# A change to a kernel

A Trainium2 kernel in raw Bass. Each change is traced through the code before it is run; then its result is given, and at the end why.

## The inputs

From the reference program:

~~~python
kernel_name = 'mk_xattn_ffn_d2_seqx_r4_8f97bb'
~~~

The reference program's inputs, by name, type and shape:

~~~text
x: float32 [32, 128, 256]
ctx_1024: float32 [32, 128, 256]
itok_BxS2_0_31: int32 [32, 128]
mask_BxS2_ff1: float32 [32, 128]
L0_xattn_Wq: float32 [256, 256]
L0_xattn_bq: float32 [256]
L0_xattn_Wk: float32 [256, 256]
L0_xattn_bk: float32 [256]
L0_xattn_Wv: float32 [256, 256]
L0_xattn_bv: float32 [256]
L0_xattn_Wo: float32 [256, 256]
L0_xattn_bo: float32 [256]
L0_ffn_router_w: float32 [8, 256]
L0_ffn_w1: float32 [8, 1024, 256]
L0_ffn_w2: float32 [8, 256, 1024]
L0_ffn_expert_scale: float32 [8]
L1_xattn_Wq_c: float32 [256, 256]
L1_xattn_bq_c: float32 [256]
L1_xattn_Wk_s: float32 [256, 256]
L1_xattn_bk_s: float32 [256]
L1_xattn_Wv_s: float32 [256, 256]
L1_xattn_bv_s: float32 [256]
L1_xattn_Wq_s: float32 [256, 256]
L1_xattn_bq_s: float32 [256]
L1_xattn_Wk_c: float32 [256, 256]
L1_xattn_bk_c: float32 [256]
L1_xattn_Wv_c: float32 [256, 256]
L1_xattn_bv_c: float32 [256]
L1_xattn_Wg: float32 [256, 512]
L1_xattn_bg: float32 [256]
L1_ffn_Wg: float32 [256, 8]
L1_ffn_bg: float32 [8]
L1_ffn_W1: float32 [8, 256, 1024]
L1_ffn_W2: float32 [8, 256, 1024]
L1_ffn_W3: float32 [8, 1024, 256]
~~~

## The kernel

This version passes the check below. Parts that the changes do not touch are left out, as marked.

~~~python
from contextlib import ExitStack
import concourse.bass as bass
import concourse.mybir as mybir
ALU = mybir.AluOpType
ACT = mybir.ActivationFunctionType
AX = mybir.AxisListType
F32, F16, I32, U32 = mybir.dt.float32, mybir.dt.float16, mybir.dt.int32, mybir.dt.uint32
P = 128
NB = 32
D = 256
DC = D // P
HEADS, HD = 16, 16
GH = 4
NG = HEADS // GH
E = 8
# ... lines 16 to 34 left out
def build(nc, a, out):
    with ExitStack() as ctx:
# ... lines 37 to 39 left out
        def region(at, size):
            end = [map_begin + at, map_begin + at + size]
# ... lines 42 to 98 left out
        cum = sb("cum", [P, E])
# ... lines 100 to 142 left out
        def first_attention():
# ... lines 144 to 154 left out
            RB = 2
# ... lines 156 to 183 left out
            RG = 4
            gtop, gidx, gidxf = sa("gtop", [P, RG, 8]), sa("gidx", [P, RG, 8], U32), sa("gidxf", [P, RG * 2])
            gd8, ge8 = sa("gd8", [P, RG, 8]), sa("ge8", [P, RG, 8])
            ghot, gjunk = sa("ghot", [P, RG * 2, E]), sa("gjunk", [P, RG * 2, E])
            ghots16 = sa("ghots16", [P, RG, E], F16)
            gcum, gat = sa("gcum", [P, RG, E]), sa("gat", [P, RG, E])
            gslot, gsidx = sa("gslot", [P, RG * 2]), sa("gsidx", [P, 4, RG * 2], U32)
            gz, gsec = sa("gz", [P, 3, RG]), sa("gsec", [P, RG])
            gw, ges = sa("gw", [P, RG, 2]), sa("ges", [P, RG * 2])
# ... lines 193 to 217 left out
            cnt_done, cnt_read, slot_steps, slot_ready = (psem(n) for n in ("cnt_done", "cnt_read", "slot_steps", "slot_ready"))
            d8_ready, e8_ready, prob_ready, sec_ready, w_steps, w_ready = (psem(n) for n in (
                "d8_ready", "e8_ready", "prob_ready", "sec_ready", "w_steps", "w_ready"))
            GROUPS = [(b, RG) for b in range(0, NB - 2 * RG, RG)] + [(b, 2) for b in range(NB - 2 * RG, NB, 2)]
            group_of = {}
            for g, (first, n) in enumerate(GROUPS):
                for j in range(n):
                    group_of[first + j] = (g, j, n)
            def inside(b):
                return 0 <= b < NB
            def last_of(b):
                if not inside(b):
                    return None
                g, j, n = group_of[b]
                return g if j == n - 1 else None
            def scattered(g, p):
                return sum(32 * GROUPS[i][1] for i in range(g + 1) if i % 4 == p)
            def nth(b):
                return 16 * (b // 2 + 1)
            def a_sync(sp):
# ... lines 238 to 286 left out
                for d, at in ((xs[0], T), (xs[1], T)):
                    sp.dma_start(d[at:at + 1, :], zrow[0:1, :]).then_inc(s_const, 16)
# ... lines 289 to 308 left out
            def a_pool(pool):
# ... lines 310 to 374 left out
                def scatter(b, k):
                    g, j, n = group_of[b]
                    if j == 0 and k == 0:
                        pool.wait_ge(slot_ready, g + 1)
                    at = 2 * j + k
                    pool.indirect_dma_start(ids[0], bass.IndirectOffsetOnAxis(ap=gsidx[:, g % 4, at:at + 1], axis=0),
                                            pairs[:, b, :], None, bounds_check=bound, oob_is_err=False).then_inc(scat[g % 4], 16)
                def scattered_at(b, k):
                    g, j, n = group_of[b]
                    if n == RG and b < NB - 3 * RG:
                        return b + RG + 4
                    if b < NB - 6:
                        return NB - 4 + (2 * (b - NB + 3 * RG) + k) // 3
                    return min(b + 6, NB + 4)
                turn = {}
                for b in range(NB):
                    for k in range(2):
                        turn.setdefault(scattered_at(b, k), []).append((b, k))
# ... lines 393 to 403 left out
                for b in range(NB + 5):
# ... lines 405 to 407 left out
                    for c in turn.get(b, ())[0:1]:
                        scatter(*c)
                    add_bias(b - 1)
                    for c in turn.get(b, ())[1:-1]:
                        scatter(*c)
                    norm1(b + 4)
                    for c in turn.get(b, ())[1:][-1:]:
                        scatter(*c)
                for p in range(4):
                    pool.wait_ge(scat[p], scattered(len(GROUPS) - 1, p))
            def a_act(act):
# ... lines 419 to 524 left out
                def expert_exp(g):
                    n = GROUPS[g][1]
# ... lines 527 to 530 left out
                def second_exp(g):
                    n = GROUPS[g][1]
                    act.wait_ge(prob_ready, g + 1)
                    if due(g):
                        act.wait_ge(w_ready, g)
                    act.activation(gsec[:, 0:n], gz[:, 2, 0:n], ACT.Exp).then_inc(sec_ready, 1)
                for b in range(-3, NB + 7):
# ... lines 538 to 553 left out
                    if last_of(b - 3) is not None:
                        expert_exp(last_of(b - 3))
                    if last_of(b - 4) is not None:
                        second_exp(last_of(b - 4))
            def a_pe(pe):
# ... lines 559 to 564 left out
                def penalty(b, r, n):
                    seg = slice(b % RB * P, (b % RB + 1) * P)
                    first, second = (code[32 * r:32 * r + n, (b // RB) % 2, i, seg] for i in range(2))
                    pe.matmul(psum[:, SB + r, :].rearrange("p (j k) -> p j k", j=HB), first, rows(second, HB), start=True, stop=False)
                def scores(b):
                    if inside(b):
                        p = b % 2
                        pe.wait_ge(q_ready, b + 1)
                        pe.wait_ge(k_ready, b + 1)
                        pe.wait_ge(code_ld[(b // RB) % 2], 16 * NR * (b // (2 * RB) + 1))
                        for r in range(NR):
                            if due(b):
                                pe.wait_ge(exp_done[r], b)
                            penalty(b, r, NC)
                        for c in range(DC):
                            for e in range(2):
                                for r in range(NR):
                                    g = slice(32 * r, 32 * r + 32)
                                    j = 2 * c + e
                                    i = pe.matmul(psum[:, SB + r, j * P:(j + 1) * P], qeo[g, p, c, e, :], kT[g, p, c, :],
                                                  start=False, stop=(j == HB - 1))
                                    if j == HB - 1:
                                        i.then_inc(s_done[r], 1)
# ... lines 588 to 638 left out
                def transpose_x(b):
                    if inside(b):
                        pe.wait_ge(xn_ready, b + 1)
                        if due(b):
                            pe.wait_ge(q_ready, b)
                        for c in range(DC):
                            i = pe.transpose(psum[:, 0, c * P:(c + 1) * P], xn[:, c * P:(c + 1) * P], ident[:, :])
                        i.then_inc(xt_done, 1)
# ... lines 647 to 656 left out
                def project_kv(b):
                    if inside(b):
# ... lines 659 to 667 left out
                        if last_of(b - 6) is not None:
                            pe.wait_ge(cnt_read, last_of(b - 6) + 1)
# ... lines 670 to 688 left out
                def transpose_x1(b):
                    if inside(b):
# ... lines 691 to 694 left out
                        else:
                            pe.wait_ge(top_done, b)
                            if last_of(b - 2) is not None:
                                pe.wait_ge(cnt_read, last_of(b - 2) + 1)
# ... lines 699 to 709 left out
                def count(g, b):
                    n = GROUPS[g][1]
# ... lines 712 to 716 left out
                    cum, tot = 264, 264 + RG * E
                    pe.matmul(psum[:, 1, cum:cum + n * E], tri16[:, :], ghots16[:, 0:n, :].rearrange("p j e -> p (j e)"), start=True, stop=(n == 1))
                    for j in range(n - 1):
                        o = psum[:, 1, cum + (j + 1) * E:cum + n * E].rearrange("p (j e) -> p j e", e=E)
                        pe.matmul(o, ones16[:, :], rows(ghots16[:, j, :], n - 1 - j), start=False, stop=(j == n - 2))
                    for j in range(n):
                        i = pe.matmul(psum[:, 1, tot:tot + E], ones16[:, :], ghots16[:, j, :], start=(j == 0), stop=(j == n - 1))
# ... lines 724 to 730 left out
                for b in range(-3, NB + 6):
                    scores(b)
# ... lines 733 to 737 left out
                    if last_of(b - 4) is not None:
                        count(last_of(b - 4), b - 3)
# ... lines 740 to 748 left out
            def a_dve(dve, tables):
# ... lines 750 to 844 left out
                def hots(g):
                    first, n = GROUPS[g]
                    dve.wait_ge(top_done, first + n)
# ... lines 848 to 858 left out
                def slots_out(g):
                    first, n = GROUPS[g]
                    cum, tot = 264, 264 + RG * E
                    dve.wait_ge(cnt_done, g + 1)
                    if due(g):
                        dve.wait_ge(slot_ready, g)
                        dve.wait_ge(w_ready, g)
                        dve.wait_ge(cnt_read, g)
                    dve.tensor_tensor(gcum[:, 0:n, :], psum[:, 1, cum:cum + n * E].rearrange("p (j e) -> p j e", e=E), rows(carry[:, :], n),
                                      ALU.add).then_inc(slot_steps, 1)
                    dve.wait_ge(slot_steps, 4 * g + 1)
                    dve.tensor_tensor(carry[:, :], psum[:, 1, tot:tot + E], carry[:, :], ALU.add).then_inc(cnt_read, 1)
                    dve.tensor_tensor(gat[:, 0:n, :], gcum[:, 0:n, :], rows(regions[:, 0, :], n), ALU.add).then_inc(slot_steps, 1)
                    dve.wait_ge(slot_steps, 4 * g + 2)
                    dve.tensor_tensor(gjunk[:, 0:2 * n, :].rearrange("p (j k) e -> p j k e", k=2), ghot[:, 0:2 * n, :].rearrange("p (j k) e -> p j k e", k=2),
                                      gat[:, 0:n, :].unsqueeze(2).to_broadcast([P, n, 2, E]), ALU.mult).then_inc(slot_steps, 1)
                    dve.wait_ge(slot_steps, 4 * g + 3)
                    dve.tensor_reduce(gslot[:, 0:2 * n], gjunk[:, 0:2 * n, :], AX.X, ALU.add).then_inc(slot_steps, 1)
                    dve.wait_ge(slot_steps, 4 * g + 4)
                    if due(g - 3):
                        dve.wait_ge(scat[g % 4], scattered(g - 4, g % 4))
                    dve.tensor_copy(slots[:, first:first + n, :].rearrange("p j k -> p (j k)"), gslot[:, 0:2 * n])
                    dve.tensor_copy(gsidx[:, g % 4, 0:2 * n], gslot[:, 0:2 * n]).then_inc(slot_ready, 1)
                def probability(g):
                    first, n = GROUPS[g]
# ... lines 884 to 894 left out
                def weights_out(g):
                    first, n = GROUPS[g]
# ... lines 897 to 908 left out
                    dve.tensor_tensor(routew[:, first:first + n, :].rearrange("p j k -> p (j k)"), ges[:, 0:2 * n],
# ... lines 910 to 934 left out
                for b in range(-3, NB + 7):
# ... lines 936 to 938 left out
                    if last_of(b - 4) is not None:
                        slots_out(last_of(b - 4))
                        if last_of(b - 4) == len(GROUPS) - 1:
                            tables(dve)
                    combine(b - 1)
                    if last_of(b - 5) is not None:
                        weights_out(last_of(b - 5))
                    if last_of(b - 3) is not None:
                        hots(last_of(b - 3))
# ... lines 948 to 950 left out
                    if last_of(b - 4) is not None:
                        probability(last_of(b - 4))
                    if b >= 0:
                        stats1(b + 4)
            def clear(pool):
                pool.wait_ge(w_ready, len(GROUPS))
# ... lines 957 to 964 left out
        def first_experts():
# ... lines 966 to 1026 left out
            def tables(dve):
# ... lines 1028 to 1033 left out
                for s in (1, 2, 4):
# ... lines 1035 to 1037 left out
                    src, dst = dst, (bend2 if dst is bend else bend)
                assert src is bend
# ... lines 1040 to 1136 left out
            def b_pe(pe, fold):
                pe.wait_ge(t_ready, 1)
                expert = {}
                def weights(e, c, part, at, n):
                    return arena[:, bass.ds(e * (CH0 * 2 * F) + (c * 2 + part) * F + at, n)]
# ... lines 1142 to 1173 left out
                def transpose_x(j):
                    if inside(j):
                        p = j % NT
                        sp.wait_ge(xlo_ready, j + 1)
                        if due(j - NT + 1):
                            sp.wait_ge(up_done, 2 * (j - NT + 1))
                        sp.dma_start_transpose(xT[:, p, :, :, :].rearrange("p h c t -> p (h c) t"),
                                               x16[:, p, :, :].rearrange("p h d -> p (h d)")).then_inc(xT_ld[p], 16)
# ... lines 1182 to 1202 left out
        def second_attention():
# ... lines 1204 to 1232 left out
            res = sa("res", [P, DC, P])
            RG, NS = 4, 5
            gtop, gidx, gidxf = sa("gtop", [P, RG, 8]), sa("gidx", [P, RG, 8], U32), sa("gidxf", [P, RG * 2])
            gd, ge, gz = sa("gd", [P, RG]), sa("ge", [P, RG]), sa("gz", [P, RG])
            ghot, gjunk = sa("ghot", [P, RG * 2, E]), sa("gjunk", [P, RG * 2, E])
            ghots16 = sa("ghots16", [P, RG, E], F16)
            gcum, gat = sa("gcum", [P, RG, E]), sa("gat", [P, RG, E])
            gslot = sa("gslot", [P, RG * 2])
            gsidx, gsidw = sa("gsidx", [P, NS, RG * 2], U32), sa("gsidw", [P, NS, RG * 2, 2], I32)
            c_const, c_cast = sem("c_const"), psem("c_cast")
            turn_done, turn_out, col_done, col_out, fold_done, fold_out = (psem(f"c_{n}") for n in ("turn", "turno", "col", "colo", "fold", "foldo"))
            yg_ld, x_ld, ctx_ld = load_sems("c_gather"), [sem(f"c_row{i}") for i in range(6)], load_sems("c_ctx")
            xs_st, scat = load_sems("c_xs_st"), [sem(f"c_scat{i}") for i in range(NS)]
            x2_steps, x2_ready, n1_stat, n1_rstd, xn_ready, xt_done, xnT_ready = (psem(f"c_{n}") for n in (
                "x2s", "x2", "n1stat", "n1rstd", "xn", "xt", "xnT"))
            ts_done, tc_done, ts_out, tc_out, vs_done, vc_done, vs_ready, vc_ready = (psem(f"c_{n}") for n in (
                "tsp", "tcp", "tso", "tco", "vsp", "vcp", "vs", "vc"))
            s_done, m_steps, m_ready, e_done, p_steps, p_ready, tp_done, pT_ready = (psem(f"c_{n}") for n in (
                "s", "ms", "m", "e", "ps", "p", "tp", "pT"))
            pv_done, both_ready, gate_done, th_ready, r_steps, r_ready, back_done, x3_ready = (psem(f"c_{n}") for n in (
                "pv", "both", "gate", "th", "rs", "r", "back", "x3"))
            n2_steps, n2_stat, n2_rstd, xn2_ready, x2t_done, x2T_ready, lg_done, top_steps, top_done = (psem(f"c_{n}") for n in (
                "n2s", "n2stat", "n2rstd", "xn2", "x2t", "x2T", "lg", "tops", "top"))
# ... lines 1256 to 1262 stand in the diff
                    group_of[first + j] = (g, j, n)
            def inside(b):
                return 0 <= b < NB
            def last_of(b):
                if not inside(b):
                    return None
                g, j, n = group_of[b]
                return g if j == n - 1 else None
            def scattered(g):
                return sum(32 * GROUPS[i][1] for i in range(g + 1) if i % NS == g % NS)
            def nth(b, n=2):
                return 16 * (b // n + 1)
            NL = 15
            def load_weights(eng, i):
                loads_ = [(w[n][:, :, :], a[f"L1_{n}"]) for n in WN]
                loads_ += [(wvc[:, :, 0:D], a["L1_Wv_c"]), (wvs[:, :, 0:D], a["L1_Wv_s"])]
                loads_ += [(wg[:, :, :], a["L1_Wg"]), (wr[:, :, :], a["L1_router"])]
                loads_ += [(t[:, :], a[f"L1_{n}"]) for t, n in ((bqc, "bqc"), (bks, "bks"), (bqs, "bqs"), (bkc, "bkc"), (bg, "bg"))]
                loads_ += [(bv[:, d, 0:D], a[f"L1_{n}"].partition_broadcast(P)) for d, n in enumerate(("bvc", "bvs"))]
                assert len(loads_) == NL
                if i == 0:
                    eng.wait_ge(a_cleared, 1)
                if i < NL:
# ... lines 1286 to 1307 left out
            def fold_pe(pe, j):
                def turn(t, bank):
# ... lines 1310 to 1313 left out
                def column(at, wt, bias):
                    for k in range(DC):
                        for o in range(DC):
                            pe.matmul(psum[:, 0, at + k:at + k + 1], wt[:, o, k * P:(k + 1) * P], bias[:, o:o + 1], start=(o == 0), stop=(o == DC - 1))
                def dot(at, x, y):
                    for o in range(DC):
                        i = pe.matmul(psum[:, 0, at:at + 1], x[:, o:o + 1].to_broadcast([P, P]), y[:, o:o + 1], start=(o == 0), stop=(o == DC - 1))
# ... lines 1321 to 1326 left out
                if j == FOLD:
                    pe.wait_ge(c_const, 16 * NL)
                    turn(w["Wq_c"], 0)
                    turn(w["Wk_s"], 5)
                elif j == FOLD + 3:
                    pe.wait_ge(turn_out, 2)
                    turn(w["Wq_s"], 0)
                    turn(w["Wk_c"], 5)
                elif j == FOLD + 6:
# ... lines 1336 to 1338 left out
                elif j == FOLD + 9:
# ... lines 1340 to 1343 left out
                elif j == FOLD + 12:
                    product(w["Wq_c"], w["Wk_s"], 5)
                elif j == FOLD + 15:
# ... lines 1347 to 1356 left out
            def fold_dve(dve, j):
# ... lines 1358 to 1361 left out
                if j == FOLD + 10:
                    dve.wait_ge(col_done, 1)
                    dve.tensor_scalar(bm[:, :, :].rearrange("p d c -> p (d c)"), psum[:, 0, 0:4], SC, None, ALU.mult)
                    for wt, at in ((wvc, 4), (wvs, 6)):
                        dve.tensor_scalar(wt[:, :, D:D + 1].rearrange("p c a -> p (c a)"), psum[:, 0, at:at + 2], SC, None, ALU.mult)
# ... lines 1367 to 1370 left out
            def c_sync(sp, first_weights):
# ... lines 1372 to 1390 left out
                for p in range(NS):
                    sp.wait_ge(scat[p], scattered(len(GROUPS) - NS + (p - len(GROUPS)) % NS))
            def c_pool(pool):
# ... lines 1394 to 1413 left out
                        pool.tensor_scalar(rstd1[:, p, 1:2], mv1[:, p, 0:1], rstd1[:, p, 0:1], -1.0, ALU.mult, ALU.mult).then_inc(n1_rstd, 1)
                def norm2(b):
                    if inside(b):
                        p = b % 2
                        pool.wait_ge(n2_stat, b + 1)
                        if due(b - 1):
                            pool.wait_ge(xn2_ready, b - 1)
                        pool.tensor_scalar(rstd2[:, p, 0:1], mv2[:, p, 1:2], EPS, None, ALU.add).then_inc(n2_rstd, 1)
                        pool.wait_ge(n2_rstd, b * 3 + 1)
                        pool.tensor_tensor(rstd2[:, p, 0:1], rstd2[:, p, 0:1], minus_half[:, :], ALU.pow).then_inc(n2_rstd, 1)
                        pool.wait_ge(n2_rstd, b * 3 + 2)
                        pool.tensor_scalar(rstd2[:, p, 1:2], mv2[:, p, 0:1], rstd2[:, p, 0:1], -1.0, ALU.mult, ALU.mult).then_inc(n2_rstd, 1)
                def scatter(b, k):
                    g, j, n = group_of[b]
                    if j == 0 and k == 0:
                        pool.wait_ge(slot_ready, g + 1)
                        pool.wait_ge(w_ready, g + 1)
                    at = 2 * j + k
                    pool.indirect_dma_start(ids[1], bass.IndirectOffsetOnAxis(ap=gsidx[:, g % NS, at:at + 1], axis=0),
                                            gsidw[:, g % NS, at, :], None, bounds_check=bound, oob_is_err=False).then_inc(scat[g % NS], 16)
                turn = {}
                at = 0
                for b in range(NB):
# ... lines 1437 to 1443 stand in the diff
                gather(0)
                gather(1)
                norm1(0)
# ... lines 1447 to 1462 stand in the diff
                for p in range(NS):
                    pool.wait_ge(scat[p], scattered(len(GROUPS) - NS + (p - len(GROUPS)) % NS))
            def c_act(act):
                act.wait_ge(a_cleared, 1)
                act.wait_ge(c_cast, 1)
                act.wait_ge(fold_out, 2)
                act.wait_ge(col_out, 1)
                def normalise_x(b):
                    if inside(b):
                        act.wait_ge(n1_rstd, 3 * b + 3)
                        if due(b):
                            act.wait_ge(xt_done, b)
                        act.activation(xn[:, :], x6[:, b % 6, :], ACT.Identity, bias=rstd1[:, b % 2, 1:2], scale=rstd1[:, b % 2, 0:1]).then_inc(xn_ready, 1)
                def xnT_out(b):
                    if inside(b):
                        act.wait_ge(xt_done, b + 1)
                        if due(b - 1):
                            act.wait_ge(s_done, b - 1)
                        act.activation(xT[:, b % 2, :, :].rearrange("p c t -> p (c t)"), psum[:, 4, D:2 * D], ACT.Copy).then_inc(xnT_ready, 1)
                def turned_out(b, d, t, done, ready):
                    if inside(b):
                        act.wait_ge(done, b + 1)
                        if due(b - 1):
# ... lines 1486 to 1490 left out
                def ctx_out(b):
                    turned_out(b, 0, tsT, ts_done, ts_out)
                def rows_out(b):
                    turned_out(b, 1, tcT, tc_done, tc_out)
# ... lines 1495 to 1509 left out
                def both_out(b):
                    if inside(b):
                        act.wait_ge(pv_done, b + 1)
                        if due(b - 1):
                            act.wait_ge(r_ready, b - 1)
                        act.activation(both[:, b % 2, :, :, :].rearrange("p d c t -> p (d c t)"), psum[:, 5, :], ACT.Copy).then_inc(both_ready, 1)
# ... lines 1516 to 1523 left out
                def normalise_x3(b):
                    if inside(b):
                        p = b % 2
                        act.wait_ge(n2_rstd, 3 * b + 3)
                        if due(b - 1):
                            act.wait_ge(xs_st[p], nth(b - 2))
                            act.wait_ge(x2t_done, b - 1)
                        act.activation(xn2[:, p, :], xnew[:, p, :], ACT.Identity, bias=rstd2[:, p, 1:2],
                                       scale=rstd2[:, p, 0:1]).then_inc(xn2_ready, 1)
                def x2T_out(b):
                    if inside(b):
                        act.wait_ge(x2t_done, b + 1)
                        if due(b):
                            act.wait_ge(lg_done, b)
                        act.activation(xn2T[:, :, :].rearrange("p c t -> p (c t)"), psum[:, 3, D:2 * D], ACT.Copy).then_inc(x2T_ready, 1)
                def second_exp(g):
                    n = GROUPS[g][1]
                    act.wait_ge(d_ready, g + 1)
                    if due(g):
                        act.wait_ge(w_ready, g)
                    act.activation(ge[:, 0:n], gd[:, 0:n], ACT.Exp).then_inc(ge_ready, 1)
                normalise_x(0)
                xnT_out(0)
                ctx_out(0)
# ... lines 1548 to 1566 stand in the diff
                def project(wt, src, at):
                    for o in range(DC):
                        for c in range(DC):
                            i = pe.matmul(psum[:, 0, at + o * P:at + (o + 1) * P], wt[:, c, o * P:(o + 1) * P], src[:, c, :],
                                          start=(c == 0), stop=(c == DC - 1))
                    return i
                def project_v(wt, src, bank):
                    for c in range(DC):
                        i = pe.matmul(psum[:, bank, 0:D + 1], src[:, c, :], wt[:, c, :], start=(c == 0), stop=(c == DC - 1))
                    return i
                def from_ctx(b):
                    if inside(b):
                        pe.wait_ge(ctx_ld[b % 2], nth(b))
                        if due(b):
                            pe.wait_ge(tc_out, b)
                        project(ms, ctxT[:, b % 2, :, :], 0).then_inc(ts_done, 1)
                        if due(b):
                            pe.wait_ge(vs_ready, b)
                        project_v(wvs, ctxT[:, b % 2, :, :], 2).then_inc(vs_done, 1)
                def transpose_x(b):
                    if inside(b):
                        pe.wait_ge(xn_ready, b + 1)
                        if due(b):
                            pe.wait_ge(xnT_ready, b)
                        if due(b - 1):
                            pe.wait_ge(pT_ready, b - 1)
                        for c in range(DC):
                            i = pe.transpose(psum[:, 4, D + c * P:D + (c + 1) * P], xn[:, c * P:(c + 1) * P], ident[:, :])
                        i.then_inc(xt_done, 1)
                def from_rows(b):
                    if inside(b):
                        pe.wait_ge(xnT_ready, b + 1)
                        pe.wait_ge(ts_out, b + 1)
                        project(mc, xT[:, b % 2, :, :], D).then_inc(tc_done, 1)
                        if due(b):
                            pe.wait_ge(vc_ready, b)
                        project_v(wvc, xT[:, b % 2, :, :], 1).then_inc(vc_done, 1)
                def scores(b):
                    if inside(b):
                        pe.wait_ge(ts_out, b + 1)
                        if due(b):
                            pe.wait_ge(e_done, b)
                        if due(b - 2):
                            pe.wait_ge(x2T_ready, b - 2)
                        for c in range(DC):
                            pe.matmul(psum[:, 3, P:2 * P], tsT[:, b % 2, c, :], xT[:, b % 2, c, :], start=(c == 0), stop=(c == DC - 1))
                        pe.wait_ge(tc_out, b + 1)
                        for c in range(DC):
                            i = pe.matmul(psum[:, 3, 0:P], tcT[:, b % 2, c, :], ctxT[:, b % 2, c, :], start=(c == 0), stop=(c == DC - 1))
                        i.then_inc(s_done, 1)
# ... lines 1617 to 1623 left out
                def values(b):
                    if inside(b):
# ... lines 1626 to 1630 left out
                        for d in range(2):
                            for c in range(DC):
                                at = (d * DC + c) * P
                                i = pe.matmul(psum[:, 5, at:at + P], va[:, b % 2, 1 - d, c * P:(c + 1) * P], prT[:, d, :], start=True, stop=True)
# ... lines 1635 to 1660 left out
                def logits(b):
                    if inside(b):
                        pe.wait_ge(x2T_ready, b + 1)
                        if due(b):
                            pe.wait_ge(top_done, b)
                        if last_of(b - 1) is not None:
                            pe.wait_ge(cnt_read, last_of(b - 1) + 1)
                        for c in range(DC):
                            i = pe.matmul(psum[:, 7, 0:E], xn2T[:, c, :], wr[:, c, :], start=(c == 0), stop=(c == DC - 1))
                        i.then_inc(lg_done, 1)
                def count(g):
                    n = GROUPS[g][1]
                    pe.wait_ge(hot_ready, g + 1)
                    if due(g):
                        pe.wait_ge(cnt_read, g)
                    cum, tot = E, E + RG * E
                    pe.matmul(psum[:, 7, cum:cum + n * E], tri16[:, :], ghots16[:, 0:n, :].rearrange("p j e -> p (j e)"), start=True, stop=(n == 1))
                    for j in range(n - 1):
                        o = psum[:, 7, cum + (j + 1) * E:cum + n * E].rearrange("p (j e) -> p j e", e=E)
                        pe.matmul(o, ones16[:, :], rows(ghots16[:, j, :], n - 1 - j), start=False, stop=(j == n - 2))
                    for j in range(n):
                        i = pe.matmul(psum[:, 7, tot:tot + E], ones16[:, :], ghots16[:, j, :], start=(j == 0), stop=(j == n - 1))
                    i.then_inc(cnt_done, 1)
                pe.wait_ge(fold_out, 2)
                pe.wait_ge(col_out, 1)
                from_ctx(0)
                transpose_x(0)
# ... lines 1688 to 1705 stand in the diff
                def add_experts(b):
                    if inside(b):
                        x, rw = x6[:, b % 6, :], routew[:, b, :]
                        dve.wait_ge(yg_ld[b % 2], 2 * nth(b))
                        dve.wait_ge(x_ld[b % 6], nth(b, 6))
                        if due(b - 1):
                            dve.wait_ge(n1_rstd, 3 * (b - 1))
                        dve.scalar_tensor_tensor(out=ytmp[:, :], in0=yg[:, b % 2, 0, :], scalar=rw[:, 0:1], in1=x,
                                                 op0=ALU.mult, op1=ALU.add).then_inc(x2_steps, 1)
                        dve.wait_ge(x2_steps, 2 * b + 1)
                        dve.scalar_tensor_tensor(out=x, in0=yg[:, b % 2, 1, :], scalar=rw[:, 1:2], in1=ytmp[:, :],
                                                 op0=ALU.mult, op1=ALU.add).then_inc(x2_ready, 1)
                        dve.wait_ge(x2_ready, b + 1)
                        dve.bn_stats(st1[:, :], x).then_inc(x2_steps, 1)
                        dve.wait_ge(x2_steps, 2 * b + 2)
                        dve.bn_aggr(mv1[:, b % 2, :], st1[:, :]).then_inc(n1_stat, 1)
                def softmax(b):
                    if inside(b):
                        dve.wait_ge(s_done, b + 1)
                        q = va[:, b % 2, :, D:D + 1].rearrange("p d a -> p (d a)")
                        dve.tensor_reduce(mtop[:, :], psum[:, 3, 0:2 * P].rearrange("p (d k) -> p d k", d=2), AX.X, ALU.max).then_inc(m_steps, 1)
                        dve.wait_ge(m_steps, 2 * b + 1)
                        dve.tensor_tensor(mtop[:, :], mtop[:, :], q, ALU.add).then_inc(m_steps, 1)
# ... lines 1729 to 1768 left out
                def vs_out(b):
                    if inside(b):
                        dve.wait_ge(vs_done, b + 1)
                        if due(b - 1):
                            dve.wait_ge(pv_done, b - 1)
                        dve.tensor_tensor(va[:, b % 2, 1, :], psum[:, 2, 0:D + 1], bv[:, 1, :], ALU.add).then_inc(vs_ready, 1)
                def vc_out(b):
                    if inside(b):
                        dve.wait_ge(vc_done, b + 1)
                        dve.tensor_tensor(va[:, b % 2, 0, :], psum[:, 1, 0:D + 1], bv[:, 0, :], ALU.add).then_inc(vc_ready, 1)
# ... lines 1779 to 1790 left out
                def hots(g):
                    first, n = GROUPS[g]
                    dve.wait_ge(top_done, first + n)
                    if due(g):
                        dve.wait_ge(ge_ready, g)
                        dve.wait_ge(cnt_done, g)
                        dve.wait_ge(slot_ready, g)
                    dve.tensor_copy(gidxf[:, 0:2 * n].rearrange("p (j k) -> p j k", k=2), gidx[:, 0:n, 0:2]).then_inc(hot_steps, 1)
                    dve.tensor_tensor(gd[:, 0:n], gtop[:, 0:n, 1:2].rearrange("p j a -> p (j a)"), gtop[:, 0:n, 0:1].rearrange("p j a -> p (j a)"),
                                      ALU.subtract).then_inc(d_ready, 1)
                    dve.wait_ge(hot_steps, 2 * g + 1)
                    dve.tensor_tensor(ghot[:, 0:2 * n, :], rows(iota8[:, :], 2 * n), cols(gidxf[:, 0:2 * n], E), ALU.is_equal).then_inc(hot_steps, 1)
                    dve.wait_ge(hot_steps, 2 * g + 2)
                    pick = ghot[:, 0:2 * n, :].rearrange("p (j k) e -> p j k e", k=2)
                    dve.tensor_tensor(ghots16[:, 0:n, :], pick[:, :, 0, :], pick[:, :, 1, :], ALU.add).then_inc(hot_ready, 1)
                def weights_out(g):
                    first, n = GROUPS[g]
                    to = gsidw[:, g % NS, 0:2 * n, :].rearrange("p (j k) a -> p j k a", k=2)
                    of = lambda k: to[:, :, k, 1:2].bitcast(F32).rearrange("p j a -> p (j a)")
                    dve.wait_ge(ge_ready, g + 1)
                    if due(g - NS + 1):
                        dve.wait_ge(scat[g % NS], scattered(g - NS))
                    dve.tensor_scalar(gz[:, 0:n], ge[:, 0:n], 1.0, H_SCALE * W_SCALE, ALU.add, ALU.mult).then_inc(w_steps, 1)
                    dve.tensor_copy(to[:, :, :, 0:1].rearrange("p j k a -> p j (k a)"), cols(tokens[:, first:first + n], 2))
                    dve.wait_ge(w_steps, 2 * g + 1)
# ... lines 1816 to 1831 stand in the diff
                                             op0=ALU.is_le, op1=ALU.mult).then_inc(slot_steps, 1)
                    dve.wait_ge(slot_steps, m + 3)
                    dve.tensor_tensor(gjunk[:, 0:2 * n, :].rearrange("p (j k) e -> p j k e", k=2), ghot[:, 0:2 * n, :].rearrange("p (j k) e -> p j k e", k=2),
                                      gat[:, 0:n, :].unsqueeze(2).to_broadcast([P, n, 2, E]), ALU.mult).then_inc(slot_steps, 1)
                    dve.wait_ge(slot_steps, m + 4)
                    dve.tensor_reduce(gslot[:, 0:2 * n], gjunk[:, 0:2 * n, :], AX.X, ALU.add).then_inc(slot_steps, 1)
                    dve.wait_ge(slot_steps, m + 5)
                    dve.tensor_scalar(gslot[:, 0:2 * n], gslot[:, 0:2 * n], float(SPARE1), None, ALU.add).then_inc(slot_steps, 1)
                    dve.wait_ge(slot_steps, m + 6)
                    if due(g - NS + 1):
                        dve.wait_ge(scat[g % NS], scattered(g - NS))
                    dve.tensor_copy(gsidx[:, g % NS, 0:2 * n], gslot[:, 0:2 * n]).then_inc(slot_ready, 1)
                add_experts(0)
                vs_out(0)
                add_experts(1)
                vc_out(0)
                for b in range(NB + 3):
                    softmax(b)
# ... lines 1850 to 1864 stand in the diff
        NQ = len(PIECES)
        UW = 2 * DC * P + D
        RING = 4
        assert NQ + CBLK == 8 and PIECES[-1][1] == P
        def second_experts():
            work = region(SHARED + 44 * 1024, WEIGHTS - 44 * 1024)
            def sa(name, shape, dt=F32):
                return work("d_" + name, shape, dt)
            slot_ids = sa("slot_ids", [P, E * CBLK, 2], I32)
            gi = sa("gi", [P, E * CBLK], I32)
            xg = sa("xg", [P, 2, CBLK, D])
            xT = sa("xT", [P, 2, 2, DC, CAP], F16)
            wst = sa("wst", [P, 2, UW])
            w16 = sa("w16", [P, RING, 2, UW], F16)
            sg = sa("sg", [P, 2, CAP])
            hf = sa("hf", [P, 2, CAP])
            h16 = sa("h16", [P, 2, 2, CAP], F16)
            rowsum = sa("rowsum", [P, CBLK, D])
            d_ids, d_idx, w_ld = load_sems("d_ids"), psem("d_idx"), load_sems("d_weights")
            g_ld = [[sem(f"d_gather{p}_{k}") for k in range(CBLK)] for p in range(2)]
            row_ld, d_clear = sem("d_row_load"), psem("d_clear")
            whi, wlo, tx_done, xhi, xlo = (psem(f"d_{n}") for n in ("whi", "wlo", "tx", "xhi", "xlo"))
            up_done, silu_done, h_ready, hhi, hlo, down_done, y_ready = (psem(f"d_{n}") for n in (
                "up", "silu", "h", "hhi", "hlo", "down", "y"))
# ... lines 1889 to 1902 left out
            def d_sync(sp):
                for i, (first, last) in enumerate(((0, CBLK), (CBLK, E * CBLK))):
                    sp.dma_start(slot_ids[:, first:last, :], ids[1][first * P:last * P, :].rearrange("(j p) a -> p j a", p=P),
# ... lines 1906 to 1913 left out
            def d_pool(pool):
# ... lines 1915 to 1917 left out
                for i, (first, last) in enumerate(((0, CBLK), (CBLK, E * CBLK))):
                    pool.wait_ge(d_ids[i], 16)
                    pool.tensor_copy(gi[:, first:last], slot_ids[:, first:last, 0:1].rearrange("p k a -> p (k a)")).then_inc(d_idx, 1)
# ... lines 1921 to 1952 left out
            def d_pe(pe):
                def transpose_x(e, p, k):
                    pe.wait_ge(g_ld[p][k], 16 * (e // 2 + 1))
                    if due(CBLK * e + k):
                        pe.wait_ge(xlo, CBLK * e + k)
                    for c in range(DC):
                        i = pe.transpose(psum[:, NQ - 1, 2 * P + c * P:2 * P + (c + 1) * P], xg[:, p, k, c * P:(c + 1) * P], ident[:, :])
                    i.then_inc(tx_done, 1)
                def up(e, p, fc, q):
                    u = e * FC + fc
                    at, n = PIECES[q]
# ... lines 1964 to 1969 left out
                    for m in range(2):
                        terms = [(c, px, pw) for c in range(DC) for px, pw in ((0, 0), (1, 0), (0, 1))]
                        for k, (c, px, pw) in enumerate(terms):
                            col = (m * DC + c) * P
                            i = pe.matmul(psum[:, q, m * n:(m + 1) * n], w16[:, fc % RING, pw, col:col + P], xT[:, p, px, c, at:at + n],
# ... lines 1975 to 2004 left out
            def d_act(act):
# ... lines 2006 to 2015 left out
                def silu(u, fc, q):
                    at, n = PIECES[q]
# ... lines 2018 to 2020 left out
                    act.activation(sg[:, fc % 2, at:at + n], psum[:, q, 0:n], ACT.Silu, scale=1.0 / (X_SCALE * W_SCALE)).then_inc(silu_done, 1)
# ... lines 2022 to 2042 left out
            def d_dve(dve):
# ... lines 2044 to 2054 left out
                def hidden(u, fc, q):
                    at, n = PIECES[q]
# ... lines 2057 to 2059 left out
                    dve.scalar_tensor_tensor(out=hf[:, fc % 2, at:at + n], in0=psum[:, q, n:2 * n], scalar=H_SCALE / (X_SCALE * W_SCALE),
                                             in1=sg[:, fc % 2, at:at + n], op0=ALU.mult, op1=ALU.mult).then_inc(h_ready, 1)
# ... lines 2062 to 2172 left out
~~~

## The check

Each version is built for the chip and then run in the instruction-level simulator with its race detector on. The run must end, and the outputs must be finite and agree with the reference within bounds. A version can fail by a data race, a semaphore race, a deadlock, NaN or inf, wrong values, a read of memory that it has not written, or a refusal by the build. The simulator fills memory that was never written with NaN and refuses most reads of bytes that still belong to an earlier tile.

## Change 1, to the kernel above

~~~diff
--- before.py
+++ after.py
@@ -1256,7 +1256,7 @@
             d_ready, ge_ready, hot_steps, hot_ready, cnt_done, cnt_read, slot_steps, slot_ready, w_steps, w_ready = (psem(f"c_{n}") for n in (
                 "d", "ge", "hots", "hot", "cnt", "cntr", "slots", "slot", "ws", "w"))
             SC = D ** -0.5
-            GROUPS = [(b, RG) for b in range(0, NB - 2 * RG, RG)] + [(NB - 8, 2), (NB - 6, 2), (NB - 4, 2), (NB - 2, 1), (NB - 1, 1)]
+            GROUPS = [(b, RG) for b in range(0, NB - RG, RG)] + [(NB - 4, 2), (NB - 2, 1), (NB - 1, 1)]
             group_of = {}
             for g, (first, n) in enumerate(GROUPS):
                 for j in range(n):
@@ -1437,7 +1437,7 @@
                     g, j, n = group_of[b]
                     for k in range(2):
                         at = max(at, b - j + n + 3)
-                        if len(turn.get(at, ())) == 3:
+                        if len(turn.get(at, ())) == (2 if at < NB - 3 else 4):
                             at += 1
                         turn.setdefault(at, []).append((b, k))
                 assert max(turn) == NB + 3
@@ -1447,16 +1447,11 @@
                 gather(2)
                 norm1(1)
                 for b in range(NB + 4):
-                    s = turn.get(b, ())
                     norm2(b - 2)
-                    for c in s[0:1]:
+                    for c in turn.get(b, ()):
                         scatter(*c)
                     norm1(b + 2)
-                    for c in s[1:2]:
-                        scatter(*c)
                     gather(b + 3)
-                    for c in s[2:3]:
-                        scatter(*c)
                 for p in range(2):
                     pool.wait_ge(x3_st[p], nth(NB - 2 + p))
                     pool.wait_ge(xs_st[p], nth(NB - 2 + p))
@@ -1548,19 +1543,19 @@
                 normalise_x(1)
                 rows_out(0)
                 xnT_out(1)
-                for b in range(NB + 2):
+                for b in range(NB + 3):
+                    if last_of(b - 3) is not None:
+                        second_exp(last_of(b - 3))
                     expo(b)
+                    ctx_out(b + 1)
                     normalise_x3(b - 2)
-                    ctx_out(b + 1)
                     gate(b - 1)
                     x2T_out(b - 2)
+                    rows_out(b + 1)
                     pT_out(b)
                     normalise_x(b + 2)
-                    rows_out(b + 1)
-                    if last_of(b - 2) is not None:
-                        second_exp(last_of(b - 2))
+                    both_out(b)
                     xnT_out(b + 2)
-                    both_out(b)
             def c_pe(pe):
                 pe.wait_ge(a_cleared, 1)
                 pe.wait_ge(c_const, 16 * NL)
@@ -1688,18 +1683,18 @@
                 from_rows(0)
                 transpose_x(1)
                 for b in range(NB + 3):
+                    scores(b)
                     if last_of(b - 3) is not None:
                         count(last_of(b - 3))
-                    scores(b)
                     from_ctx(b + 1)
                     gate(b - 1)
                     transpose_x3(b - 2)
+                    from_rows(b + 1)
                     transpose_p(b)
                     logits(b - 2)
-                    from_rows(b + 1)
-                    transpose_x(b + 2)
                     values(b)
                     back(b - 1)
+                    transpose_x(b + 2)
             def c_dve(dve):
                 dve.wait_ge(a_cleared, 1)
                 dve.wait_ge(c_const, 16 * NL)
@@ -1816,16 +1811,19 @@
                     dve.reciprocal(of(0), gz[:, 0:n]).then_inc(w_steps, 1)
                     dve.wait_ge(w_steps, 2 * g + 2)
                     dve.tensor_tensor(of(1), of(0), ge[:, 0:n], ALU.mult).then_inc(w_ready, 1)
-                def slots_out(g):
+                def places(g):
                     first, n = GROUPS[g]
-                    cum, tot, m = E, E + RG * E, 6 * g
+                    cum, tot = E, E + RG * E
                     dve.wait_ge(cnt_done, g + 1)
                     if due(g):
                         dve.wait_ge(cnt_read, g)
                     dve.tensor_tensor(gcum[:, 0:n, :], psum[:, 7, cum:cum + n * E].rearrange("p (j e) -> p j e", e=E), rows(carry[:, :], n),
                                       ALU.add).then_inc(slot_steps, 1)
-                    dve.wait_ge(slot_steps, m + 1)
+                    dve.wait_ge(slot_steps, 6 * g + 1)
                     dve.tensor_tensor(carry[:, :], psum[:, 7, tot:tot + E], carry[:, :], ALU.add).then_inc(cnt_read, 1)
+                def slots_out(g):
+                    first, n = GROUPS[g]
+                    m = 6 * g
                     dve.tensor_tensor(gat[:, 0:n, :], gcum[:, 0:n, :], rows(regions[:, 1, :], n), ALU.add).then_inc(slot_steps, 1)
                     dve.wait_ge(slot_steps, m + 2)
                     dve.scalar_tensor_tensor(out=gat[:, 0:n, :], in0=gcum[:, 0:n, :], scalar=float(CAP), in1=gat[:, 0:n, :],
@@ -1850,15 +1848,20 @@
                     g = last_of(b - 3)
                     if g is not None:
                         weights_out(g)
-                        slots_out(g)
                     normalise(b)
+                    if g is not None:
+                        places(g)
                     add_experts(b + 2)
                     mix(b - 1)
+                    vs_out(b + 1)
+                    vc_out(b + 1)
+                    if g is not None and last_of(b - 2) is not None:
+                        slots_out(g)
                     top(b - 2)
                     if last_of(b - 2) is not None:
                         hots(last_of(b - 2))
-                    vs_out(b + 1)
-                    vc_out(b + 1)
+                    elif g is not None:
+                        slots_out(g)
                     residual(b - 1)
             return c_sync, c_pool, c_act, c_pe, c_dve, load_weights, scaled, first_rows, fold_pe, fold_act, fold_dve
         PIECES = [(at, min(2 * P, CAP - at)) for at in range(0, CAP, 2 * P)]
~~~

### Trace

1. Hunks in order.
 - `GROUPS` changes from 11 groups to 10: seven of 4 (first 0..24), then (28,2), (30,1), (31,1).
 - The `turn` cap goes from 3 per turn to 2, or 4 from turn 29 on.
 - Pool issues all scatters of a turn after `norm2` and before `norm1`.
 - ACT runs to `NB + 3`. `second_exp` moves to the front under `last_of(b - 3)`, `ctx_out` and `rows_out` move earlier, and `both_out` precedes `xnT_out`.
 - PE puts `scores` before `count`, `from_rows` before `transpose_p`, and `transpose_x` last. Banks 0, 1, 3, 4, 5, 6, 7 are involved.
 - DVE splits `slots_out` into `places` (bank 7, `gcum`, `carry`) and the rest.
 - DVE moves `vs_out`/`vc_out` before `top`, and `slots_out` lands before `top` or after it.

2. Does `assert max(turn) == NB + 3` hold?
 - Start of a group is `first + n + 3`. Group 0: turns 7,7,8,8,9,9,10,10. Group 1 starts at 11.
 - Group 5 (first 20) starts at 27: two at 27, two at 28, four at 29. Group 6 (24): four at 31, four at 32.
 - Group 7 (28,2): 33 four times. Group 8: 34 twice. Group 9: 31+1+3 = 35 twice.
 - The maximum is 35, the Pool loop ends at b=35, and all 64 scatters are issued once.

3. Final waits: `scattered(len(GROUPS) - NS + (p - len(GROUPS)) % NS)` with length 10 gives group 5+p, whose residue is p. It is the last group of each residue, so the sum equals the total on `scat[p]`. `group_of` covers 0..31 without a gap, and `gsidx` holds RG*2 = 8 columns.

4. Slot reuse of `gsidx`/`gsidw`. Taking `due(x)` as x > 0, as its uses suggest, `due(g - NS + 1)` is first true at g=5. It waits for group 0's scatters, issued in turns 7..10, while DVE reaches `weights_out(5)` at b=26. For g=9 (b=34) it waits for group 4, issued in turns 23..26. At each wait no scatter of group g itself is in flight, so the target is exactly what could have been added.

5. `slot_steps` after the split.
 - `places` adds one and waits `6 * g + 1`. `slots_out` adds gat (2), scaled gat (3), gjunk (4), gslot (5), offset (6), with waits m+2..m+6. The sum is 6 per group as before.
 - `slots_out` reads `gcum`, whose write was waited for in `places` by `6 * g + 1`.
 - Can `places(g+1)` overwrite `gcum` early? It waits `cnt_done` g+2, count waits `hot_ready` g+2, and `hots(g+1)` waits `slot_ready` g+1. The chain is closed.

6. Is `slots_out` called exactly once, and before the hots that needs it?
 - Middle: group 0 ends at row 3. DVE b=6: g=0, `last_of(4)` is None, so it runs after `top(4)` by the `elif`. `hots(1)` comes at b=9.
 - Tail: b=32 has g=7 and `last_of(30)=8`, so `slots_out(7)` precedes `hots(8)`, which waits `slot_ready` 8. b=33 has g=8 and `last_of(31)=9`; same branch.
 - b=34 has g=9 and None, so the `elif` is taken. The early branch is what removes the deadlock that the late placement would give for size-1 groups.

7. Tail cycle through ACT and PE.
 - `hots(9)` at DVE 33 waits `ge_ready` 9 and `cnt_done` 9. ACT 33 starts with `second_exp(8)`, needing `d_ready` 9 (`hots(8)`, DVE 32) and `w_ready` 8 (DVE 32).
 - PE 33 `count(8)` needs `hot_ready` 9 and `cnt_read` 8, both from DVE 32.
 - ACT 34 exists because of `range(NB + 3)`, so `weights_out(9)` gets `ge_ready` 10. In general, DVE b's `weights_out` needs ACT's first item of b, and that needs only DVE b-1.

8. Bank 7. `count(g)` writes after `hot_ready` g+1, hence after the group's last `top`. In the same PE trip, `logits(b - 2)` waits `cnt_read`, `last_of(b - 1) + 1` in its own index. For PE 6 this is `logits(4)` waiting `cnt_read` 1. `places(0)` at DVE 6 provides it before `top(4)`. `cnt_read` is on the second PSUM read, and the first was waited for. No overlap and no cycle.

9. PE trip b against the others.
 - `from_rows(b+1)` now precedes `transpose_p(b)`. It needs `xnT_ready` b+2 (ACT b-1), `ts_out` b+2 (`ctx_out(b+1)`, early in ACT b) and `vc_ready` b+1 (DVE b-1).
 - Before it stands `transpose_x3(b-2)`, whose waits are left out. `normalise_x3(b-2)` precedes gate on ACT and needs Pool's `norm2(b-2)`, fed by residual of DVE b-1.
 - Bank 0: `from_ctx` waits `tc_out`, `from_rows` waits `ts_out`, so PE never writes there beside an ACT read.

10. Bank 4. `transpose_x(b+2)` waits `xnT_ready` b+2 and `pT_ready` b+1, so both reads of the bank are over. `transpose_p(b)` has its waits left out, but `from_rows(b+1)` ahead of it now waits `xnT_ready` b+2, the previous `xnT_out`. For b=31 `from_rows(32)` is not inside; there `from_rows(31)` waited only 32, which is already the last x transpose. Bank 4 stays ordered on that side.

11. Did `values(b)` lean on the `transpose_x(b+2)` that used to precede it, with its `pT_ready` wait? For b=30 and 31 that call was not inside in the old order, so nothing before `values` supplied it there. The unseen wait lines 1626 to 1630 must therefore carry it. ACT's `both_out(b)` needs `values(b)`, and `xnT_out(b+2)` needs the later `transpose_x`; the two queues agree in order.

12. `vs_out(b+1)` overwrites `va[(b+1)%2]`. It waits `pv_done` b, that is `values(b-1)`, from PE b-1. It also waits `vs_done` b+2 from `from_ctx(b+1)` of PE b, and `vc_out` waits for `from_rows(b+1)`. Neither PE call needs anything later in DVE b. `mix(b-1)` needs gate of ACT b, which stands before `rows_out`. The following `top(b-2)` needs `logits`, past `transpose_p(b)`, served by `normalise(b)` earlier on DVE.

13. `xT[b%2]` is rewritten by `xnT_out(b+2)` after `s_done` b+1, when `scores(b)` and the earlier `from_rows(b)` are complete, since matmuls finish in program order. `tsT`/`tcT` waits are partly left out, but their writers keep the same block index.

14. Pool. Scatters in turn b precede `norm1(b+2)`. Group 0's first at turn 7 waits `slot_ready` 1 and `w_ready` 1 from DVE 6. DVE 6 needs `norm1` up to row 7 at most and `gather(8)`, issued in Pool 5. In turn 33 group 7 needs DVE 32. No trip of DVE waits on the Pool trip whose scatters wait for it.

15. Weighing: no cycle, miscount or unordered access appears in the printed lines. The riskiest new access is `slots_out` around `hots` in the tail, which rewrites `ghot`; it is closed by `if g is not None and last_of(b - 2) is not None:` with the `slot_ready` wait. Residual risk lies in the unseen gate, back and transpose waits. The forecast is a pass.

Verdict before the run: it passes the check (chance of passing: 84 in 100).

### Result

The version passed the check. It also gave the right result on a Trainium2 chip.

## Why change 1 passed

A near version deadlocked:

~~~text
DeadlockException: Deadlock detected!
simulate(): machine quiescent with 14 timeline(s) still parked — deadlock:
  Core 0: DVE waits for an instruction of its own.
  Core 0: DVE is stuck at I-37690 (TensorCopy, kernel.py:1793): c_slot (Sem168) is 7 and must be >= 8. DVE I-37707 (TensorCopy, kernel.py:1841) would add 1, but comes 10 instructions after this wait, on the same engine; 2 more instructions would add to it.
  Core 0: PL is stuck at I-3789 (EventSemaphore, just before kernel.py:1421): c_n2stat (Sem153) is 31 and must be >= 32. DVE I-37716 (BNStatsAggregate, kernel.py:1763
~~~

From that version to this one:

~~~diff
--- before.py
+++ after.py
@@ -1856,8 +1856,10 @@
                     vs_out(b + 1)
                     vc_out(b + 1)
+                    if g is not None and last_of(b - 2) is not None:
+                        slots_out(g)
                     top(b - 2)
                     if last_of(b - 2) is not None:
                         hots(last_of(b - 2))
-                    if g is not None:
+                    elif g is not None:
                         slots_out(g)
                     residual(b - 1)
~~~

The easiest break is the tail, where groups shrink to one row. `hots(g)` contains `dve.wait_ge(slot_ready, g)`, and only `slots_out` on the same DVE queue raises that semaphore. At b=32, `last_of(29)` is 7 and `last_of(30)` is 8, so `slots_out(7)` and `hots(8)` fall in one trip. The line `if g is not None and last_of(b - 2) is not None:` puts `slots_out(7)` first. The same happens at b=33 with groups 8 and 9. In all other trips the `elif` runs it after `top`, with no `hots` beside it.

The near version always called `slots_out(g)` after `hots`. Its message shows this: DVE waits for `c_slot` at 8 while it is 7, and the increment comes 10 instructions later on the same engine. Two more increments follow it, those of groups 8 and 9. Pool waits for `c_n2stat` 32, likely because `residual(31)` stands at the end of that same DVE trip.

The kernel before the change called `slots_out(g)` right after `weights_out(g)`, ahead of `hots`, which protected it. The deciding rule comes from the code and the message: a wait cannot be met by an instruction issued later on its own in-order queue.

The trace in hindsight. The forecast was right. Step 6 decided it: it ran b=32, 33 and 34, and saw that the early branch removes a deadlock, which the near run then showed. 

Recounted: 10 groups, last turn 35, six `slot_steps` per group, group 0 scattered in turns 7 to 10, `scat` reuse first awaited at g=5.

Step 11 rests on left-out lines: it infers that the waits of `values` carry `pT_ready`. Steps 9, 10 and 13 also leave the waits of `transpose_x3`, `transpose_p` and part of those for `tsT`/`tcT` unseen. The pass settles these doubts for the simulator. The chip run gave the right result, though it does not prove every ordering.

To carry over. When work on an in-order queue is moved later in a loop over groups of varying size, run by hand the trips where the smallest groups make consecutive groups meet, and check that each increment is still issued before a same-queue wait for it.
